# Expert stage: slot rows carry their token number, and expert outputs are scattered straight to token order instead of being gathered after the last block

A Trainium2 kernel in raw Bass, reviewed for correctness before it was run.

## The reference

~~~python
import numpy as np
import jax
import jax.numpy as jnp
def _softmax(x, axis=-1):
    return jax.nn.softmax(x, axis=axis)
def _gelu(x):
    return jax.nn.gelu(x, approximate=True)
def _silu(x):
    return jax.nn.silu(x)
def _sigmoid(x):
    return jax.nn.sigmoid(x)
def _layernorm(x, axis=-1, eps=1e-05):
    m = jnp.mean(x, axis=axis, keepdims=True)
    v = jnp.var(x, axis=axis, keepdims=True)
    return (x - m) / jnp.sqrt(v + eps)
def _scatter_add(tgt, idx, src, axis=0):
    return tgt.at[idx].add(src)
def _segment_sum(src, seg, n):
    return jax.ops.segment_sum(src, seg, n)
kernel_name = 'mk_hybrid_d1_jaxref_r8_8b538b'
def setup_inputs(seed: int=0):
    np.random.seed(seed)
    _w = jnp.asarray
    def _L0_attn_a_setup():
        import jax, jax.numpy as jnp
        import numpy as np
        B, T, C = (8, 256, 128)
        key = jax.random.key(seed)
        ks = jax.random.split(key, 5)
        x = jax.random.normal(ks[0], (B, T, C), dtype=jnp.float32)
        Wq = jax.random.normal(ks[1], (C, C), dtype=jnp.float32) * 0.01
        Wk = jax.random.normal(ks[2], (C, C), dtype=jnp.float32) * 0.01
        Wv = jax.random.normal(ks[3], (C, C), dtype=jnp.float32) * 0.01
        Wo = jax.random.normal(ks[4], (C, C), dtype=jnp.float32) * 0.01
        bo = jnp.zeros((C,), dtype=jnp.float32)
        return {'x': x, 'Wq': Wq, 'Wk': Wk, 'Wv': Wv, 'Wo': Wo, 'bo': bo}
    _L0_attn_a_in = _L0_attn_a_setup()
    def _L0_attn_b_setup():
        import jax, jax.numpy as jnp
        import numpy as np
        D_MODEL = 128
        N_HEADS = 16
        D_K = D_MODEL // N_HEADS
        key = jax.random.key(seed)
        ks = jax.random.split(key, 11)
        s = 1.0 / np.sqrt(D_MODEL)
        x = jax.random.normal(ks[0], (2, 256, D_MODEL), dtype=jnp.float32)
        Wq = jax.random.uniform(ks[1], (D_MODEL, D_MODEL), jnp.float32, -s, s)
        bq = jax.random.uniform(ks[2], (D_MODEL,), jnp.float32, -s, s)
        Wk = jax.random.uniform(ks[3], (D_MODEL, D_MODEL), jnp.float32, -s, s)
        bk = jax.random.uniform(ks[4], (D_MODEL,), jnp.float32, -s, s)
        Wv = jax.random.uniform(ks[5], (D_MODEL, D_MODEL), jnp.float32, -s, s)
        bv = jax.random.uniform(ks[6], (D_MODEL,), jnp.float32, -s, s)
        Wo = jax.random.uniform(ks[7], (D_MODEL, D_MODEL), jnp.float32, -s, s)
        bo = jax.random.uniform(ks[8], (D_MODEL,), jnp.float32, -s, s)
        gamma = jnp.ones((D_MODEL,), jnp.float32)
        beta = jnp.zeros((D_MODEL,), jnp.float32)
        return {'x': x, 'Wq': Wq, 'bq': bq, 'Wk': Wk, 'bk': bk, 'Wv': Wv, 'bv': bv, 'Wo': Wo, 'bo': bo, 'gamma': gamma, 'beta': beta}
    _L0_attn_b_in = _L0_attn_b_setup()
    def _L0_ffn_setup():
        import jax, jax.numpy as jnp
        import numpy as np
        B, S, DIM, FFN, E = (4, 256, 128, 512, 8)
        key = jax.random.key(seed)
        k0, k1, k2, k3 = jax.random.split(key, 4)
        scale = 0.02
        return {'hidden_states': jax.random.normal(k0, (B, S, DIM), jnp.float32), 'router_w': jax.random.normal(k1, (DIM, E), jnp.float32) * scale, 'router_b': jnp.zeros((E,), jnp.float32), 'w1': jax.random.normal(k2, (E, DIM, 2 * FFN), jnp.float32) * scale, 'w2': jax.random.normal(k3, (E, FFN, DIM), jnp.float32) * scale}
    _L0_ffn_in = _L0_ffn_setup()
    _d = {'L0_attn_a_x': _L0_attn_a_in['x'], 'L0_attn_a_Wq': _L0_attn_a_in['Wq'], 'L0_attn_a_Wk': _L0_attn_a_in['Wk'], 'L0_attn_a_Wv': _L0_attn_a_in['Wv'], 'L0_attn_a_Wo': _L0_attn_a_in['Wo'], 'L0_attn_a_bo': _L0_attn_a_in['bo'], 'L0_attn_b_Wq': _L0_attn_b_in['Wq'], 'L0_attn_b_bq': _L0_attn_b_in['bq'], 'L0_attn_b_Wk': _L0_attn_b_in['Wk'], 'L0_attn_b_bk': _L0_attn_b_in['bk'], 'L0_attn_b_Wv': _L0_attn_b_in['Wv'], 'L0_attn_b_bv': _L0_attn_b_in['bv'], 'L0_attn_b_Wo': _L0_attn_b_in['Wo'], 'L0_attn_b_bo': _L0_attn_b_in['bo'], 'L0_attn_b_gamma': _L0_attn_b_in['gamma'], 'L0_attn_b_beta': _L0_attn_b_in['beta'], 'L0_ffn_router_w': _L0_ffn_in['router_w'], 'L0_ffn_router_b': _L0_ffn_in['router_b'], 'L0_ffn_w1': _L0_ffn_in['w1'], 'L0_ffn_w2': _L0_ffn_in['w2']}
    _x0 = _d['L0_attn_a_x']
    _d['L0_attn_a_x'] = jax.random.normal(jax.random.fold_in(jax.random.key(seed), 1), (2, 1024, 128), dtype=_x0.dtype)
    del _x0
    return _d
def reference(L0_attn_a_x, L0_attn_a_Wq, L0_attn_a_Wk, L0_attn_a_Wv, L0_attn_a_Wo, L0_attn_a_bo, L0_attn_b_Wq, L0_attn_b_bq, L0_attn_b_Wk, L0_attn_b_bk, L0_attn_b_Wv, L0_attn_b_bv, L0_attn_b_Wo, L0_attn_b_bo, L0_attn_b_gamma, L0_attn_b_beta, L0_ffn_router_w, L0_ffn_router_b, L0_ffn_w1, L0_ffn_w2):
    def _L0_attn_a_ref(x, Wq, Wk, Wv, Wo, bo):
        import jax, jax.numpy as jnp
        import numpy as np
        B, T, C = (8, 256, 128)
        Bn, Tn, Cn = x.shape
        q = jnp.einsum('btc,dc->btd', x, Wq) * 0.1
        k = jnp.einsum('btc,dc->btd', x, Wk) * 0.1
        v = jnp.einsum('btc,dc->btd', x, Wv)
        att = jnp.einsum('bqd,bkd->bqk', q, k)
        rows = jnp.arange(Tn)
        mask = (rows[:, None] >= rows[None, :]).astype(x.dtype)
        att = att * mask - (1.0 - mask)
        att = att / (jnp.sum(att, axis=-1, keepdims=True) + 1e-05)
        y = jnp.einsum('bqk,bkd->bqd', att, v)
        y = jnp.einsum('btc,dc->btd', y, Wo) + bo
        return y
    def _L0_attn_b_ref(x, Wq, bq, Wk, bk, Wv, bv, Wo, bo, gamma, beta):
        import jax, jax.numpy as jnp
        import numpy as np
        D_MODEL = 128
        N_HEADS = 16
        D_K = D_MODEL // N_HEADS
        B, S, D = x.shape
        q = (x @ Wq + bq).reshape(B, S, N_HEADS, D_K).transpose(0, 2, 1, 3)
        k = (x @ Wk + bk).reshape(B, S, N_HEADS, D_K).transpose(0, 2, 1, 3)
        v = (x @ Wv + bv).reshape(B, S, N_HEADS, D_K).transpose(0, 2, 1, 3)
        scale = 1.0 / jnp.sqrt(jnp.float32(D_K))
        scores = jnp.einsum('bhqd,bhkd->bhqk', q, k) * scale
        attn = jax.nn.softmax(scores, axis=-1)
        context = jnp.einsum('bhqk,bhkd->bhqd', attn, v)
        context = context.transpose(0, 2, 1, 3).reshape(B, S, D)
        output = context @ Wo + bo
        y = x + output
        mu = jnp.mean(y, axis=-1, keepdims=True)
        var = jnp.mean(jnp.square(y - mu), axis=-1, keepdims=True)
        return (y - mu) * jax.lax.rsqrt(var + 1e-05) * gamma + beta
    def _L0_ffn_ref(hidden_states, router_w, router_b, w1, w2):
        import jax, jax.numpy as jnp
        import numpy as np
        B, S, DIM, FFN, E = (4, 256, 128, 512, 8)
        b, s, d = hidden_states.shape
        x = hidden_states.reshape(-1, d)
        logits = x @ router_w + router_b
        route = jax.nn.softmax(logits, axis=1)
        max_prob = jnp.max(route, axis=1, keepdims=True)
        max_ind = jnp.argmax(route, axis=1)
        out = jnp.zeros_like(x)
        num_experts = w1.shape[0]
        for e in range(num_experts):
            h = x @ w1[e]
            a, g = jnp.split(h, 2, axis=1)
            y = jax.nn.silu(a) * g @ w2[e]
            out = jnp.where((max_ind == e)[:, None], y, out)
        out = out * max_prob
        return out.reshape(b, s, d)
    x = L0_attn_a_x
    x = x + _L0_attn_a_ref(_layernorm(x, axis=-1), L0_attn_a_Wq, L0_attn_a_Wk, L0_attn_a_Wv, L0_attn_a_Wo, L0_attn_a_bo)
    x = x + _L0_ffn_ref(_layernorm(x, axis=-1), L0_ffn_router_w, L0_ffn_router_b, L0_ffn_w1, L0_ffn_w2)
    x = x + _L0_attn_b_ref(_layernorm(x, axis=-1), L0_attn_b_Wq, L0_attn_b_bq, L0_attn_b_Wk, L0_attn_b_bk, L0_attn_b_Wv, L0_attn_b_bv, L0_attn_b_Wo, L0_attn_b_bo, L0_attn_b_gamma, L0_attn_b_beta)
    x = x + _L0_ffn_ref(_layernorm(x, axis=-1), L0_ffn_router_w, L0_ffn_router_b, L0_ffn_w1, L0_ffn_w2)
    return x
_drawn_inputs = setup_inputs
def setup_inputs(seed=0):
    import zlib
    import numpy as np
    out = dict(_drawn_inputs(seed))
    spreads = {'L0_attn_a_bo': (0.0, 0.1),
     'L0_attn_b_gamma': (1.0, 0.2),
     'L0_attn_b_beta': (0.0, 0.1),
     'L0_ffn_router_b': (0.0, 0.8)}
    factors = {'L0_attn_a_Wq': 8.0,
     'L0_attn_a_Wk': 7.315,
     'L0_attn_a_Wv': 8.0,
     'L0_attn_a_Wo': 8.0,
     'L0_attn_b_Wq': 8.0,
     'L0_attn_b_bq': 8.0,
     'L0_attn_b_Wk': 8.0,
     'L0_attn_b_bk': 8.0,
     'L0_attn_b_Wv': 3.238,
     'L0_attn_b_bv': 3.436,
     'L0_ffn_router_w': 8.0,
     'L0_ffn_w1': 8.0,
     'L0_ffn_w2': 8.0}
    for name, (base, spread) in spreads.items():
        noise = np.random.default_rng([zlib.crc32(name.encode()), seed]).standard_normal(out[name].shape)
        drawn = base * np.exp(spread * noise) if base else spread * noise
        out[name] = jnp.asarray(drawn.astype(out[name].dtype))
    for name, factor in factors.items():
        out[name] = (out[name] * factor).astype(out[name].dtype)
    return out
~~~

## The kernel before

This version passed the check below.

Parts that the change does not touch are left out, as marked.

~~~python
from contextlib import ExitStack
import concourse.bass as bass
from concourse import mybir
F32 = mybir.dt.float32
BF16 = mybir.dt.bfloat16
I32 = mybir.dt.int32
ACT = mybir.ActivationFunctionType
ALU = mybir.AluOpType
AX_X = mybir.AxisListType.X
P = 128
BATCH, SEQ = 2, 1024
NT = BATCH * SEQ // P
CH = SEQ // P
LN_EPS = 1e-5
EXPERTS, FFN = 8, 512
FJ = FFN // P
BLOCKS = NT + EXPERTS - 1
HEADS, DK = 16, 8
HG = 4
QH = 512
PARTS = 3
PRODUCTS = [(a, b) for a in range(PARTS) for b in range(PARTS - a)]
PROWS = len(PRODUCTS) * DK
SHIFT_ROW = 2 * PROWS
ROWS = SHIFT_ROW + PARTS
SCALE = (1.0 / DK) ** 0.5
HGROUPS = HEADS // HG
UNITS = BATCH * SEQ // QH
KT = SEQ // P
QT = QH // P
def constants():
    import numpy as np
    p = np.arange(P)
    e = np.arange(EXPERTS)
    rows = [
        np.eye(P),
        (p[:, None] < p[None, :]),
        np.tile(EXPERTS - e, (P, 1)),
        np.tile(P * np.arange(NT), (P, 1)),
        np.tile((e[None, :] <= e[:, None]).reshape(1, -1), (P, 1)),
        np.tile(np.arange(BLOCKS), (P, 1)),
    ]
    return np.ascontiguousarray(np.concatenate(rows, axis=1).astype(np.float32))
CONST_COLS = 2 * P + EXPERTS + NT + EXPERTS * EXPERTS + BLOCKS
def hybrid_layer(nc, x, a_wq, a_wk, a_wv, a_wo, a_bo, b_wq, b_bq, b_wk, b_bk, b_wv, b_bv, b_wo, b_bo,
                 b_gamma, b_beta, router_w, router_b, w1, w2, consts, out):
    with ExitStack() as ctx:
        def sb(name, shape, dt=F32):
            return ctx.enter_context(nc.sbuf_tensor(name, shape, dt))
        scope = [ctx]
        used = []
        def sem(name):
            used.append(scope[-1].enter_context(nc.semaphore(name)))
            return used[-1]
        def own(stack):
            return lambda name, shape, dt=F32: stack.enter_context(nc.sbuf_tensor(name, shape, dt))
        def dram(name, shape, dt):
            return nc.dram_tensor(name, shape, dt, kind="Internal").ap()
        psum = ctx.enter_context(nc.psum_tensor("psum", [P, 8, 512], F32))
        banks = [psum[:, n, :] for n in range(8)]
        X = sb("X", [P, NT, P])
        H = sb("H", [P, NT, P])
        work = sb("work", [P, NT, P])
        tab = sb("tab", [P, CONST_COLS])
        ident = tab[:, 0:P]
        before = tab[:, P:2 * P]
        at = 2 * P
        rank_rev = tab[:, at:at + EXPERTS]
        at += EXPERTS
        thresholds = tab[:, at:at + NT]
        at += NT
        upto = tab[:, at:at + EXPERTS * EXPERTS]
        at += EXPERTS * EXPERTS
        block_no = tab[:, at:at + BLOCKS]
        ident_bf = sb("ident_bf", [P, P], BF16)
        before_bf = sb("before_bf", [P, P], BF16)
        ones_bf = sb("ones_bf", [P, P], BF16)
        neg_ones = sb("neg_ones", [P, P])
        zero_pad = sb("zero_pad", [P, P])
        w1_sb = sb("w1_sb", [P, EXPERTS, 2 * FFN])
        w2_sb = sb("w2_sb", [P, EXPERTS, FJ, P])
        rw_sb = sb("rw_sb", [P, EXPERTS])
        rb_sb = sb("rb_sb", [P, EXPERTS])
        abo_sb = sb("abo_sb", [P, P])
        bw_sb = sb("bw_sb", [P, 4, P])
        bcol = sb("bcol", [P, 2])
        brow = sb("brow", [P, 4, P])
        stats = sb("stats", [P, NT, 6])
        mean = sb("mean", [P, NT])
        var = sb("var", [P, NT])
        rstd = sb("rstd", [P, NT])
        ln_a = sb("ln_a", [P, NT])
        ln_b = sb("ln_b", [P, NT])
        const_in = sem("const_in")
        w1_in, w2_in, bw_in = sem("w1_in"), sem("w2_in"), sem("bw_in")
        pad_in = sem("pad_in")
        scattered = sem("scattered")
        gathered = [sem(f"gathered{g}") for g in range(4)]
        slots_dram = dram("slots", [BLOCKS * P, P], F32)
        ys_dram = dram("ys", [BLOCKS * P, P], F32)
        qd = dram("q_parts", [len(PRODUCTS), BATCH * P, SEQ], BF16)
        kd = dram("k_parts", [len(PRODUCTS), BATCH * P, SEQ], BF16)
        def tile_of(t, i):
            return t[:, bass.ds(i, 1), :].rearrange("p a b -> p (a b)")
        def linker(eng, done):
            count = [0]
            def link(ins):
                count[0] += 1
                ins.then_inc(done, 1)
                eng.wait_ge(done, count[0])
            return link
        def norm_stats(dve, link, src, stats_done, var_ready, std_ready):
# ... lines 113 to 115 left out
            link(dve.tensor_tensor(mean[:], stats[:, :, 1], stats[:, :, 4], ALU.add))
            link(dve.tensor_scalar(mean[:], mean[:], 0.5, None, ALU.mult))
            link(dve.tensor_tensor(ln_a[:], stats[:, :, 1], stats[:, :, 4], ALU.subtract))
            link(dve.scalar_tensor_tensor(ln_a[:], ln_a[:], 0.25, ln_a[:], ALU.mult, ALU.mult))
            link(dve.tensor_tensor(ln_b[:], stats[:, :, 2], stats[:, :, 5], ALU.add))
            link(dve.scalar_tensor_tensor(var[:], ln_b[:], 1.0 / P, ln_a[:], ALU.mult, ALU.add))
            dve.tensor_scalar(var[:], var[:], LN_EPS, None, ALU.add).then_inc(var_ready, 1)
            dve.wait_ge(std_ready, 1)
            link(dve.reciprocal(rstd[:], ln_a[:]))
# ... lines 125 to 133 left out
        def linear_attention(sb):
            VX = P + 1
# ... lines 136 to 148 left out
            acc = sb("acc", [P, BATCH, CH, VX])
            tail = sb("tail", [P, BATCH, CH, VX])
            later = sb("later", [P, BATCH, CH, VX])
            rden = sb("rden", [P, NT])
            x_in, aw_in = sem("a_x_in"), sem("a_w_in")
            cast_done = sem("a_cast")
            wT_done, wT_copied, wp_done, wp_copied = (sem(f"a_{n}") for n in ("wT", "wTc", "wp", "wpc"))
            link_d, stats_done, var_ready, std_ready = (sem(f"a_{n}") for n in ("link", "stats", "var", "std"))
            hn_ready, t_done, hT_ready, g_done, v_done = (sem(f"a_{n}") for n in ("hn", "t", "hT", "g", "v"))
            gT_ready, vx_ready, s_done, sT_ready, sTm_ready = (sem(f"a_{n}") for n in ("gT", "vx", "s", "sT", "sTm"))
            bd_done, o_done, o_stored, state_ready, ones_ready = (
                sem(f"a_{n}") for n in ("bd", "o", "os", "state", "ones"))
            fin, zero_ready = sem("a_fin"), sem("a_zero")
            with nc.Block() as block:
                @block.sync
                def _(sp):
                    xt = x.rearrange("b (t p) c -> p (b t) c", p=P)
                    sp.dma_start(X[:], xt).then_inc(x_in, 16)
                    sp.dma_start(tab[:], consts).then_inc(const_in, 16)
                    for n, w in enumerate((a_wq, a_wk, a_wv, a_wo)):
                        sp.dma_start(aw[:, n, :], w).then_inc(aw_in, 16)
                    sp.dma_start(abo_sb[:], a_bo.partition_broadcast(P)).then_inc(aw_in, 16)
                    sp.dma_start(rw_sb[:], router_w).then_inc(bw_in, 16)
                    sp.dma_start(rb_sb[:], router_b.partition_broadcast(P)).then_inc(bw_in, 16)
                    for n, w in enumerate((b_wq, b_wk, b_wv, b_wo)):
                        sp.dma_start(bw_sb[:, n, :], w).then_inc(bw_in, 16)
                    for n, v in enumerate((b_bq, b_bk)):
                        sp.dma_start(bcol[:, n:n + 1], v.rearrange("(c o) -> c o", o=1)).then_inc(bw_in, 16)
                    for n, v in enumerate((b_bv, b_bo, b_gamma, b_beta)):
                        sp.dma_start(brow[:, n, :], v.partition_broadcast(P)).then_inc(bw_in, 16)
                    sp.wait_ge(zero_ready, 1)
                    sp.dma_start(slots_dram.rearrange("(n p) c -> p n c", p=P),
                                 zero_pad[:].unsqueeze(1).broadcast_to([P, BLOCKS, P])).then_inc(pad_in, 16)
                    sp.dma_start(w1_sb[:], w1.rearrange("e c n -> c e n")).then_inc(w1_in, 16)
                    sp.dma_start(w2_sb[:], w2.rearrange("e (j p) c -> p e j c", p=P)).then_inc(w2_in, 16)
                @block.gpsimd
                def _(pool):
                    pool.memset(zero_pad[:], 0.0).then_inc(zero_ready, 1)
                    pool.memset(neg_ones[:], -1.0)
                    pool.memset(ones_bf[:], 1.0)
                    pool.memset(vx[:], 1.0).then_inc(ones_ready, 1)
                    pool.wait_ge(x_in, 16)
                    pool.wait_ge(cast_done, 4)
                    with pool.Fori(0, CH) as i:
                        for b in range(BATCH):
                            n = i * 2 + b + 1
                            pool.wait_ge(sT_ready, n)
                            pool.tensor_tensor(sTm[:, b, :], sT[:, b, :], keep_less_1[:], ALU.add
                                               ).then_inc(sTm_ready, 1)
                @block.vector
                def _(dve):
                    link = linker(dve, link_d)
                    dve.wait_ge(const_in, 16)
                    dve.tensor_copy(ident_bf[:], ident).then_inc(cast_done, 1)
                    dve.tensor_copy(before_bf[:], before).then_inc(cast_done, 1)
                    link(dve.tensor_tensor(keep[:], before, ident, ALU.add))
                    dve.tensor_scalar(keep_less_1[:], keep[:], 1.0, None, ALU.subtract).then_inc(cast_done, 2)
                    for b in range(BATCH):
                        dve.memset(state[:, b, :], 0.0).then_inc(state_ready, 1)
# ... lines 208 to 210 left out
                    with dve.Fori(0, CH) as i:
                        for b in range(BATCH):
                            t = i + b * CH
                            dve.tensor_scalar(hn[:, b, :], tile_of(X, t), mean[:, bass.ds(t, 1)],
                                              rstd[:, bass.ds(t, 1)], ALU.subtract, ALU.mult
                                              ).then_inc(hn_ready, 1)
                        for b in range(BATCH):
# ... lines 218 to 223 left out
                        for b in range(BATCH):
                            n = i * 2 + b + 1
                            dve.wait_ge(bd_done, n)
                            dve.tensor_copy(tail[:, b, bass.ds(i, 1), :].rearrange("p a c -> p (a c)"),
                                            banks[4 * b + 3][:, 0:VX]).then_inc(fin, 1)
                        for b in range(BATCH):
                            n = i * 2 + b + 1
                            dve.wait_ge(o_done, n)
                            dve.tensor_copy(acc[:, b, bass.ds(i, 1), :].rearrange("p a c -> p (a c)"),
                                            banks[4 * b + 1][:, 0:VX]).then_inc(o_stored, 1)
                            dve.tensor_tensor(state[:, b, :], banks[4 * b + 3][:, VX:2 * VX],
                                              state[:, b, :], ALU.add).then_inc(state_ready, 1)
                    dve.wait_ge(fin, BATCH * CH)
                    dve.wait_ge(o_stored, BATCH * CH)
                    link(dve.memset(later[:, :, CH - 1, :], 0.0))
# ... lines 239 to 242 left out
                    link(dve.tensor_tensor(accf, accf, later[:].rearrange("p b c v -> p (b c) v"), ALU.add))
                    link(dve.tensor_scalar(rden[:], accf[:, :, P], 1e-5, None, ALU.add))
                    link(dve.reciprocal(rden[:], rden[:]))
                    link(dve.tensor_tensor(work[:], accf[:, :, 0:P], rden[:].unsqueeze(2).broadcast_to([P, NT, P]),
                                           ALU.mult))
                    link(dve.tensor_tensor(work[:], work[:], abo_sb[:].unsqueeze(1).broadcast_to([P, NT, P]),
                                           ALU.add))
                    link(dve.tensor_tensor(X[:], X[:], work[:], ALU.add))
                @block.scalar
                def _(act):
# ... lines 253 to 266 left out
                def _(pe):
                    pe.wait_ge(const_in, 16)
                    pe.wait_ge(aw_in, 16 * 5)
                    pe.transpose(banks[0][:, 0:P], aw[:, 3, :], ident).then_inc(wT_done, 1)
                    pe.matmul(banks[1][:, 0:P], aw[:, 0, :], aw[:, 1, :], start=True, stop=True)
                    pe.wait_ge(wT_copied, 1)
# ... lines 273 to 276 left out
                    with pe.Fori(0, CH) as i:
                        for b in range(BATCH):
                            pe.wait_ge(hn_ready, i * 2 + b + 1)
                            pe.transpose(banks[4 * b][:, 0:P], hn[:, b, :], ident).then_inc(t_done, 1)
                        for b in range(BATCH):
                            n = i * 2 + b + 1
# ... lines 283 to 297 left out
                        for b in range(BATCH):
# ... lines 299 to 301 left out
                            pe.matmul(banks[4 * b + 1][:, 0:VX], sTm[:, b, :], vx[:, b, :],
                                      start=False, stop=True).then_inc(o_done, 1)
        slot_i = sb("slot_i", [P, NT], I32)
        prob = sb("prob", [P, NT])
        def experts(layer, own_sb):
            tag = f"f{layer}"
            def sb(name, shape, dt=F32):
                return own_sb(f"{tag}_{name}", shape, dt)
# ... lines 310 to 312 left out
            onehot = sb("onehot", [P, NT, EXPERTS])
            onehot_bf = sb("onehot_bf", [P, NT, EXPERTS], BF16)
            top = sb("top", [P, NT])
            slot_f = sb("slot_f", [P, NT])
            cnt = sb("cnt", [P, EXPERTS])
            cmp16 = sb("cmp16", [P, EXPERTS, NT])
            nblk = sb("nblk", [P, EXPERTS])
            cmp8 = sb("cmp8", [P, EXPERTS, EXPERTS])
            ends = sb("ends", [P, EXPERTS])
            cmpb = sb("cmpb", [1, BLOCKS, EXPERTS])
            owner_f = sb("owner_f", [1, BLOCKS])
            owner = sb("owner", [1, BLOCKS], I32)
            xin = sb("xin", [P, 2, P])
            xT = sb("xT", [P, 2, P])
            up = sb("up", [P, 2, FFN])
            gated = sb("gated", [P, 2, FFN])
            gatedT = sb("gatedT", [P, 2, FFN])
            yout = sb("yout", [P, 2, P])
            link_d, stats_done, var_ready, std_ready, h_ready = (
                sem(f"{tag}_{n}") for n in ("link", "stats", "var", "std", "h"))
            t_done, t_copied, l_done, e_in, e_done, oh_ready, r_done, slots_ready = (
                sem(f"{tag}_{n}") for n in ("t", "tc", "l", "ei", "e", "oh", "r", "slot"))
            xin_ready = [sem(f"{tag}_xin{s}") for s in range(2)]
            y_out = [sem(f"{tag}_yout{s}") for s in range(2)]
            xt_done, xT_ready, up_done, up_ready, gated_ready, gt_done, gT_ready, y_done, y_ready = (
                sem(f"{tag}_{n}") for n in ("xt", "xT", "up", "upr", "gat", "gt", "gTr", "y", "yr"))
            def steps(eng, body):
                for n in range(2):
                    body(n, n, 0)
                with eng.Fori(1, BLOCKS // 2 - 1) as i:
                    for k in range(2):
                        body(i * 2 + k, k, i)
                for n in range(BLOCKS // 2 * 2 - 2, BLOCKS + 2):
                    body(n, n % 2, n // 2)
            def inside(n, lo=0):
                return not isinstance(n, int) or lo <= n < BLOCKS
            with nc.Block() as block:
                @block.vector
                def _(dve):
# ... lines 352 to 356 left out
                    link(dve.tensor_tensor(logit[:], banks[2][:, 0:NT * EXPERTS].rearrange("p (t e) -> p t e", t=NT),
                                           rb_sb[:].unsqueeze(1).broadcast_to([P, NT, EXPERTS]), ALU.add))
                    link(dve.tensor_reduce(top[:], logit[:], AX_X, ALU.max))
                    topb = top[:].unsqueeze(2).broadcast_to([P, NT, EXPERTS])
                    revb = rank_rev.unsqueeze(1).broadcast_to([P, NT, EXPERTS])
                    dve.tensor_tensor(rt_a[:], logit[:], topb, ALU.subtract).then_inc(e_in, 1)
                    link(dve.tensor_tensor(onehot[:], logit[:], topb, ALU.is_equal))
                    link(dve.tensor_tensor(onehot[:], onehot[:], revb, ALU.mult))
                    link(dve.tensor_reduce(slot_f[:], onehot[:], AX_X, ALU.max))
                    link(dve.tensor_tensor(onehot[:], revb, slot_f[:].unsqueeze(2).broadcast_to([P, NT, EXPERTS]),
                                           ALU.is_equal))
                    dve.tensor_copy(onehot_bf[:], onehot[:]).then_inc(oh_ready, 1)
# ... lines 369 to 372 left out
                    link(dve.tensor_reduce(cnt[:], banks[4][:, 0:NT * EXPERTS].rearrange("p (t e) -> p e t", t=NT),
                                           AX_X, ALU.add))
                    link(dve.tensor_tensor(cmp16[:], cnt[:].unsqueeze(2).broadcast_to([P, EXPERTS, NT]),
                                           thresholds.unsqueeze(1).broadcast_to([P, EXPERTS, NT]), ALU.is_gt))
                    link(dve.tensor_reduce(nblk[:], cmp16[:], AX_X, ALU.add))
                    link(dve.tensor_tensor(cmp8[:], nblk[:].unsqueeze(1).broadcast_to([P, EXPERTS, EXPERTS]),
                                           upto.rearrange("p (a b) -> p a b", a=EXPERTS), ALU.mult))
                    link(dve.tensor_reduce(ends[:], cmp8[:], AX_X, ALU.add))
                    link(dve.tensor_tensor(cmpb[:], ends[0:1, :].unsqueeze(1).broadcast_to([1, BLOCKS, EXPERTS]),
                                           block_no[0:1, :].unsqueeze(2).broadcast_to([1, BLOCKS, EXPERTS]),
                                           ALU.is_le))
                    link(dve.tensor_reduce(owner_f[:], cmpb[:], AX_X, ALU.add))
                    link(dve.tensor_scalar(owner[:], owner_f[:], float(EXPERTS - 1), None, ALU.min))
                    link(dve.tensor_tensor(ends[:], ends[:], nblk[:], ALU.subtract))
                    link(dve.tensor_scalar(ends[:], ends[:], float(P), None, ALU.mult))
                    link(dve.tensor_tensor(rt_a[:], banks[3][:, 0:NT * EXPERTS].rearrange("p (t e) -> p t e", t=NT),
                                           ends[:].unsqueeze(1).broadcast_to([P, NT, EXPERTS]), ALU.add))
                    link(dve.tensor_tensor(rt_a[:], rt_a[:], onehot[:], ALU.mult))
                    link(dve.tensor_reduce(slot_f[:], rt_a[:], AX_X, ALU.add))
                    dve.tensor_copy(slot_i[:], slot_f[:]).then_inc(slots_ready, 1)
                    def step(n, s, stored):
                        if inside(n + 1):
                            dve.wait_ge(xt_done, n + 2)
                            dve.tensor_copy(xT[:, 1 - s, :], banks[5][:, 0:P]).then_inc(xT_ready, 1)
                        if inside(n):
                            dve.wait_ge(up_ready, n + 1)
                            dve.tensor_tensor(gated[:, s, :], banks[2 * s + 1][:], up[:, s, :], ALU.mult
                                              ).then_inc(gated_ready, 1)
                        if inside(n - 2):
                            dve.wait_ge(y_done, n - 1)
                            if inside(n - 2, 2):
                                dve.wait_ge(y_out[s], (stored - 1) * 16)
                            dve.tensor_copy(yout[:, s, :], banks[6][:, 0:P]).then_inc(y_ready, 1)
                    dve.wait_ge(xt_done, 1)
                    dve.tensor_copy(xT[:, 0, :], banks[5][:, 0:P]).then_inc(xT_ready, 1)
                    steps(dve, step)
                    for g in range(4):
                        dve.wait_ge(gathered[g], 16 * 4 * (layer + 1))
                        for t in range(4 * g, 4 * g + 4):
                            dve.scalar_tensor_tensor(X[:, t, :], work[:, t, :], prob[:, t:t + 1], X[:, t, :],
                                                     ALU.mult, ALU.add).then_inc(x_done, 1)
                @block.scalar
                def _(act):
                    norm_sqrt(act, var_ready, std_ready)
                    for g in range(NT // 4):
                        act.wait_ge(t_done, g + 1)
                        act.activation(hT_g[:, g % 2, :], banks[g % 2][:], ACT.Copy).then_inc(t_copied, 1)
                    act.wait_ge(e_in, 1)
                    act.activation(rt_a[:], rt_a[:], ACT.Exp).then_inc(e_done, 1)
                    def step(n, s, stored):
                        if inside(n):
                            act.wait_ge(up_done, n + 1)
                            act.activation(up[:, s, :], banks[2 * s][:], ACT.Silu).then_inc(up_ready, 1)
                        if inside(n - 1):
                            act.wait_ge(gt_done, n)
                            act.activation(gatedT[:, 1 - s, :], banks[4][:], ACT.Copy).then_inc(gT_ready, 1)
                    steps(act, step)
                @block.tensor
                def _(pe):
# ... lines 432 to 440 left out
                    for g in range(NT // 4):
                        pe.wait_ge(h_ready, 4 * g + 4)
                        for k in range(4):
                            last = pe.transpose(banks[g % 2][:, k * P:(k + 1) * P], H[:, 4 * g + k, :], ident)
                        last.then_inc(t_done, 1)
                        if g:
# ... lines 447 to 451 left out
                    pe.matmul(banks[3][:, 0:NT * EXPERTS], before_bf[:], ohf, start=True, stop=False)
                    for t in range(NT - 1):
                        last = pe.matmul(banks[3][:, (t + 1) * EXPERTS:NT * EXPERTS], ones_bf[:],
                                         onehot_bf[:, t:t + 1, :].broadcast_to([P, NT - 1 - t, EXPERTS]),
                                         start=False, stop=(t == NT - 2))
                    last.then_inc(r_done, 1)
                    pe.wait_ge(w1_in, 16)
                    pe.wait_ge(w2_in, 16)
                    def expert_of(n):
                        return pe.value_load(owner[0:1, bass.ds(n, 1)], min_val=0, max_val=EXPERTS - 1)
                    def enter(s, use):
                        pe.wait_ge(xin_ready[s], use * 16)
                        pe.transpose(banks[5][:, 0:P], xin[:, s, :], ident).then_inc(xt_done, 1)
                    def step(n, s, stored):
                        if inside(n):
                            e = expert_of(n)
                            pe.wait_ge(xT_ready, n + 1)
                            for half in range(2):
                                last = pe.matmul(banks[2 * s + half][:], xT[:, s, :],
                                                 w1_sb[:, bass.ds(e, 1), half * FFN:(half + 1) * FFN]
                                                 .rearrange("p a n -> p (a n)"), start=True, stop=True)
                            last.then_inc(up_done, 1)
                        if inside(n + 1):
                            enter(1 - s, stored + 1 + s)
                        if inside(n - 1):
                            pe.wait_ge(gated_ready, n)
                            if inside(n - 1, 1):
                                pe.wait_ge(gT_ready, n - 1)
                            for j in range(FJ):
                                last = pe.transpose(banks[4][:, j * P:(j + 1) * P],
                                                    gated[:, 1 - s, j * P:(j + 1) * P], ident)
                            last.then_inc(gt_done, 1)
                        if inside(n - 2):
                            e = expert_of(n - 2)
                            pe.wait_ge(gT_ready, n - 1)
                            if inside(n - 2, 1):
                                pe.wait_ge(y_ready, n - 2)
                            for j in range(FJ):
                                last = pe.matmul(banks[6][:, 0:P], gatedT[:, s, j * P:(j + 1) * P],
                                                 w2_sb[:, bass.ds(e, 1), j, :].rearrange("p a n -> p (a n)"),
                                                 start=(j == 0), stop=(j == FJ - 1))
                            last.then_inc(y_done, 1)
                    enter(0, 1)
                    steps(pe, step)
                @block.gpsimd
                def _(pool):
                    pool.wait_ge(pad_in, 16)
                    pool.wait_ge(slots_ready, 1)
                    pool.wait_ge(h_ready, NT)
                    for t in range(NT):
                        pool.indirect_dma_start(slots_dram, bass.IndirectOffsetOnAxis(slot_i[:, t:t + 1], 0),
                                                H[:, t, :], None).then_inc(scattered, 16)
                    pool.wait_ge(y_out[0], 16 * (BLOCKS - BLOCKS // 2))
                    pool.wait_ge(y_out[1], 16 * (BLOCKS // 2))
                    for t in range(NT):
                        pool.indirect_dma_start(work[:, t, :], None, ys_dram,
                                                bass.IndirectOffsetOnAxis(slot_i[:, t:t + 1], 0)
                                                ).then_inc(gathered[t // 4], 16)
                @block.sync
                def _(sp):
                    sp.wait_ge(scattered, 16 * NT * (layer + 1))
                    for s in range(2):
                        sp.dma_start(xin[:, s, :], slots_dram[s * P:(s + 1) * P, :]).then_inc(xin_ready[s], 16)
                    def step(n, s, stored):
                        if inside(n + 2):
                            sp.wait_ge(xt_done, n + 1)
                            sp.dma_start(xin[:, s, :], slots_dram[bass.ds((n + 2) * P, P), :]
                                         ).then_inc(xin_ready[s], 16)
                        if inside(n - 2):
                            sp.wait_ge(y_ready, n - 1)
                            sp.dma_start(ys_dram[bass.ds((n - 2) * P, P), :], yout[:, s, :]).then_inc(y_out[s], 16)
                    steps(sp, step)
        def softmax_attention(stack):
            sb = own(stack)
            ctxb = sb("ctxb", [P, NT, P])
            vall = sb("vall", [P, BATCH, KT, P])
            hT_g = sb("b_hT", [P, 2, 4 * P])
            qst = sb("qst", [P, UNITS, HG, QH], BF16)
            kst = sb("kst", [P, BATCH, 2, SEQ], BF16)
            parts = sb("parts", [P, 2, 2, PARTS, QH], BF16)
            q_in = [sem(f"q_in{s}") for s in range(UNITS)]
            k_in = [sem(f"k_in{b}") for b in range(BATCH)]
            qsrc = qd.rearrange("m (g pair r d) t -> m g pair r d t", pair=2, r=2, d=DK)
            ksrc = kd.rearrange("m (g pair r d) t -> m g pair r d t", pair=2, r=2, d=DK)
            LOADS = 4
            parts_out = [[sem(f"b_out{o}{s}") for s in range(2)] for o in range(2)]
            def stored(sp, b):
                for o in range(2):
                    for s in range(2):
                        sp.wait_ge(parts_out[o][s], 16 * PARTS * (b + 1))
            def load_q(sp, i, s):
                b, t0 = s // 2, s % 2 * QH
                for pair in range(2):
                    for r in range(2):
                        sp.dma_start(qst[PROWS * r:PROWS * (r + 1), s, 2 * pair + r, :],
                                     qsrc[:, bass.ds(i + b * HGROUPS, 1), pair, r, :, t0:t0 + QH]
                                     .rearrange("m g d t -> m (g d) t")).then_inc(q_in[s], 16)
            def load_k(sp, i, b):
                for pair in range(2):
                    for r in range(2):
                        sp.dma_start(kst[PROWS * r:PROWS * (r + 1), b, pair, :],
                                     ksrc[:, bass.ds(i + b * HGROUPS, 1), pair, r, :, :]
                                     .rearrange("m g d t -> m (g d) t")).then_inc(k_in[b], 16)
            def project(sb):
# ... lines 556 to 562 left out
                NG = NT // 4
                with nc.Block() as block:
# ... lines 565 to 571 left out
                    def _(dve):
# ... lines 573 to 586 left out
                        for n in range(2 * NG):
# ... lines 588 to 591 left out
                            if n % 2:
                                dve.wait_ge(v_done, g + 1)
                                dve.tensor_tensor(vall[:, g // 2, g % 2 * 4:g % 2 * 4 + 4, :],
                                                  banks[4 + 3 * (g % 2)].rearrange("p (t c) -> p t c", t=4),
                                                  brow[:, 0:1, :].broadcast_to([P, 4, P]), ALU.add
                                                  ).then_inc(v_ready, 1)
                        low(2 * NG - 1)
# ... lines 599 to 628 left out
                    def _(pe):
                        def turn(g):
                            pe.wait_ge(h_ready, 4 * g + 4)
                            for k in range(4):
                                last = pe.transpose(banks[g % 2][:, k * P:(k + 1) * P], H[:, 4 * g + k, :], ident)
                            last.then_inc(t_done, 1)
                        turn(0)
# ... lines 636 to 653 left out
                    def _(sp):
                        def store(n):
# ... lines 656 to 659 left out
                            for part in range(PARTS):
                                times = PARTS - part
                                dst = (qd, kd)[o][m:m + times, b * P:(b + 1) * P, t0:t0 + QH]
                                src = (parts[:, o, g % 2, part:part + 1, :].broadcast_to([P, times, QH]) if o == 0
                                       else parts[:, o, g % 2, 0:times, :])
                                sp.dma_start(dst.rearrange("m c t -> c m t"), src).then_inc(parts_out[o][g % 2], 16)
# ... lines 666 to 675 left out
            def attend(sb):
# ... lines 677 to 691 left out
                ACT_RING, DVE_RING, VALUE_BANK = 3, 2, banks[7]
                MAX_TILES = QT * HG
                PER_STEP = MAX_TILES // KT
                PER_UNIT = KT * HG + 1
# ... lines 696 to 716 left out
                closing = [("values", UNITS - 1, KT - 1, 0), ("context", UNITS - 1, 0, 0), ("turn", UNITS - 1, 0, 0)]
                def numbered(work, to_act, to_dve):
                    out, scored = [], {}
                    start = to_act
# ... lines 721 to 735 left out
                GROUP_ACT, GROUP_DVE = act_end - to_act, dve_end - to_dve
# ... lines 737 to 739 left out
                closing, _, _ = numbered(closing, act_end, dve_end)
                def in_group(work, i, repeat=1):
                    for kind, s, a, j, place in work:
                        size, ring = ((GROUP_DVE, DVE_RING) if kind in ("max", "turn") else (GROUP_ACT, ACT_RING))
# ... lines 744 to 919 left out
            def output():
                link_d, stats_done, var_ready, std_ready = (sem(f"o_{n}") for n in ("link", "stats", "var", "std"))
                t_done, t_copied, p_done, y_ready, n_ready = (sem(f"o_{n}") for n in ("t", "tc", "p", "y", "n"))
                NG = NT // 4
                with nc.Block() as block:
                    @block.vector
                    def _(dve):
                        link = linker(dve, link_d)
                        for g in range(NG):
                            dve.wait_ge(p_done, g + 1)
                            dve.tensor_tensor(work[:, 4 * g:4 * g + 4, :],
                                              banks[2 + g % 2].rearrange("p (t c) -> p t c", t=4),
                                              H[:, 4 * g:4 * g + 4, :], ALU.add).then_inc(y_ready, 1)
                        dve.wait_ge(y_ready, NG)
                        norm_stats(dve, link, work, stats_done, var_ready, std_ready)
                        for t in range(NT):
                            normed(dve, H[:, t, :], work[:, t, :], t).then_inc(n_ready, 1)
                        dve.wait_ge(n_ready, NT)
                        link(dve.tensor_tensor(H[:], H[:], brow[:, 2:3, :].broadcast_to([P, NT, P]), ALU.mult))
# ... lines 939 to 947 left out
                    def _(pe):
# ... lines 949 to 953 left out
                        for g in range(NG):
# ... lines 955 to 957 left out
                            if g >= 2:
                                pe.wait_ge(y_ready, g - 1)
                            for k in range(4):
                                last = pe.matmul(banks[2 + g % 2][:, k * P:(k + 1) * P],
# ... lines 962 to 993 left out
_INS = ["L0_attn_a_x", "L0_attn_a_Wq", "L0_attn_a_Wk", "L0_attn_a_Wv", "L0_attn_a_Wo", "L0_attn_a_bo",
# ... lines 995 to 997 left out
def kernel(**inputs):
# ... lines 999 to 1004 left out
    args = [nc.dram_tensor(name, a.shape, mybir.dt.from_np(a.dtype), kind="ExternalInput").ap()
            for name, a in arrays.items()]
    out = nc.dram_tensor("out", inputs["L0_attn_a_x"].shape, F32, kind="ExternalOutput").ap()
# ... lines 1008 to 1011 left out
~~~

## The change

Each row sent to the expert slots gains a 129th column holding its token number, and unused slots are pre-filled with numbers of spare rows. The vector engine turns that column into an index tile, and the Pool queue scatters each finished expert block directly into token order in `ys_dram` while later blocks are still computing. The sixteen indirect gathers at the end become four plain loads into `work`. Each layer gets its own pre-filled slot buffer, so the second layer starts from clean padding.

~~~diff
--- before.py
+++ after.py
@@ -38,11 +38,14 @@
         np.tile(EXPERTS - e, (P, 1)),
         np.tile(P * np.arange(NT), (P, 1)),
         np.tile((e[None, :] <= e[:, None]).reshape(1, -1), (P, 1)),
         np.tile(np.arange(BLOCKS), (P, 1)),
+        p[:, None] + P * np.arange(NT)[None, :],
+        p[:, None] + P * (NT + np.arange(BLOCKS))[None, :],
     ]
     return np.ascontiguousarray(np.concatenate(rows, axis=1).astype(np.float32))
-CONST_COLS = 2 * P + EXPERTS + NT + EXPERTS * EXPERTS + BLOCKS
+CONST_COLS = 2 * P + EXPERTS + NT + EXPERTS * EXPERTS + BLOCKS + NT + BLOCKS
+ROW = P + 1
 def hybrid_layer(nc, x, a_wq, a_wk, a_wv, a_wo, a_bo, b_wq, b_bq, b_wk, b_bk, b_wv, b_bv, b_wo, b_bo,
                  b_gamma, b_beta, router_w, router_b, w1, w2, consts, out):
     with ExitStack() as ctx:
         def sb(name, shape, dt=F32):
@@ -58,9 +61,10 @@
             return nc.dram_tensor(name, shape, dt, kind="Internal").ap()
         psum = ctx.enter_context(nc.psum_tensor("psum", [P, 8, 512], F32))
         banks = [psum[:, n, :] for n in range(8)]
         X = sb("X", [P, NT, P])
-        H = sb("H", [P, NT, P])
+        rows = sb("rows", [P, NT, ROW])
+        H = rows[:, :, 0:P]
         work = sb("work", [P, NT, P])
         tab = sb("tab", [P, CONST_COLS])
         ident = tab[:, 0:P]
         before = tab[:, P:2 * P]
@@ -71,13 +75,17 @@
         at += NT
         upto = tab[:, at:at + EXPERTS * EXPERTS]
         at += EXPERTS * EXPERTS
         block_no = tab[:, at:at + BLOCKS]
+        at += BLOCKS
+        token_no = tab[:, at:at + NT]
+        at += NT
+        empty_no = tab[:, at:at + BLOCKS]
         ident_bf = sb("ident_bf", [P, P], BF16)
         before_bf = sb("before_bf", [P, P], BF16)
         ones_bf = sb("ones_bf", [P, P], BF16)
         neg_ones = sb("neg_ones", [P, P])
-        zero_pad = sb("zero_pad", [P, P])
+        empty = sb("empty", [P, BLOCKS, ROW])
         w1_sb = sb("w1_sb", [P, EXPERTS, 2 * FFN])
         w2_sb = sb("w2_sb", [P, EXPERTS, FJ, P])
         rw_sb = sb("rw_sb", [P, EXPERTS])
         rb_sb = sb("rb_sb", [P, EXPERTS])
@@ -94,11 +102,11 @@
         const_in = sem("const_in")
         w1_in, w2_in, bw_in = sem("w1_in"), sem("w2_in"), sem("bw_in")
         pad_in = sem("pad_in")
         scattered = sem("scattered")
-        gathered = [sem(f"gathered{g}") for g in range(4)]
-        slots_dram = dram("slots", [BLOCKS * P, P], F32)
-        ys_dram = dram("ys", [BLOCKS * P, P], F32)
+        y_out = [sem(f"y_out{s}") for s in range(2)]
+        slots_dram = [dram(f"slots{n}", [BLOCKS * P, ROW], F32) for n in range(2)]
+        ys_dram = dram("ys", [(NT + BLOCKS) * P, P], F32)
         qd = dram("q_parts", [len(PRODUCTS), BATCH * P, SEQ], BF16)
         kd = dram("k_parts", [len(PRODUCTS), BATCH * P, SEQ], BF16)
         def tile_of(t, i):
             return t[:, bass.ds(i, 1), :].rearrange("p a b -> p (a b)")
@@ -157,9 +165,9 @@
             hn_ready, t_done, hT_ready, g_done, v_done = (sem(f"a_{n}") for n in ("hn", "t", "hT", "g", "v"))
             gT_ready, vx_ready, s_done, sT_ready, sTm_ready = (sem(f"a_{n}") for n in ("gT", "vx", "s", "sT", "sTm"))
             bd_done, o_done, o_stored, state_ready, ones_ready = (
                 sem(f"a_{n}") for n in ("bd", "o", "os", "state", "ones"))
-            fin, zero_ready = sem("a_fin"), sem("a_zero")
+            fin, empty_ready = sem("a_fin"), sem("a_empty")
             with nc.Block() as block:
                 @block.sync
                 def _(sp):
                     xt = x.rearrange("b (t p) c -> p (b t) c", p=P)
@@ -175,19 +183,23 @@
                     for n, v in enumerate((b_bq, b_bk)):
                         sp.dma_start(bcol[:, n:n + 1], v.rearrange("(c o) -> c o", o=1)).then_inc(bw_in, 16)
                     for n, v in enumerate((b_bv, b_bo, b_gamma, b_beta)):
                         sp.dma_start(brow[:, n, :], v.partition_broadcast(P)).then_inc(bw_in, 16)
-                    sp.wait_ge(zero_ready, 1)
-                    sp.dma_start(slots_dram.rearrange("(n p) c -> p n c", p=P),
-                                 zero_pad[:].unsqueeze(1).broadcast_to([P, BLOCKS, P])).then_inc(pad_in, 16)
+                    sp.wait_ge(empty_ready, 2)
+                    for slots in slots_dram:
+                        sp.dma_start(slots.rearrange("(n p) c -> p n c", p=P), empty[:]).then_inc(pad_in, 16)
                     sp.dma_start(w1_sb[:], w1.rearrange("e c n -> c e n")).then_inc(w1_in, 16)
                     sp.dma_start(w2_sb[:], w2.rearrange("e (j p) c -> p e j c", p=P)).then_inc(w2_in, 16)
                 @block.gpsimd
                 def _(pool):
-                    pool.memset(zero_pad[:], 0.0).then_inc(zero_ready, 1)
+                    pool.memset(empty[:], 0.0).then_inc(empty_ready, 1)
                     pool.memset(neg_ones[:], -1.0)
                     pool.memset(ones_bf[:], 1.0)
                     pool.memset(vx[:], 1.0).then_inc(ones_ready, 1)
+                    pool.wait_ge(const_in, 16)
+                    pool.tensor_copy(rows[:, :, P], token_no)
+                    pool.wait_ge(empty_ready, 1)
+                    pool.tensor_copy(empty[:, :, P], empty_no).then_inc(empty_ready, 1)
                     pool.wait_ge(x_in, 16)
                     pool.wait_ge(cast_done, 4)
                     with pool.Fori(0, CH) as i:
                         for b in range(BATCH):
@@ -321,9 +333,10 @@
             ends = sb("ends", [P, EXPERTS])
             cmpb = sb("cmpb", [1, BLOCKS, EXPERTS])
             owner_f = sb("owner_f", [1, BLOCKS])
             owner = sb("owner", [1, BLOCKS], I32)
-            xin = sb("xin", [P, 2, P])
+            xin = sb("xin", [P, 2, ROW])
+            dest = sb("dest", [P, BLOCKS], I32)
             xT = sb("xT", [P, 2, P])
             up = sb("up", [P, 2, FFN])
             gated = sb("gated", [P, 2, FFN])
             gatedT = sb("gatedT", [P, 2, FFN])
@@ -332,9 +345,11 @@
                 sem(f"{tag}_{n}") for n in ("link", "stats", "var", "std", "h"))
             t_done, t_copied, l_done, e_in, e_done, oh_ready, r_done, slots_ready = (
                 sem(f"{tag}_{n}") for n in ("t", "tc", "l", "ei", "e", "oh", "r", "slot"))
             xin_ready = [sem(f"{tag}_xin{s}") for s in range(2)]
-            y_out = [sem(f"{tag}_yout{s}") for s in range(2)]
+            dest_ready = sem(f"{tag}_dest")
+            y_in = [sem(f"{tag}_y_in{g}") for g in range(NT // 4)]
+            Y_USES = (BLOCKS - BLOCKS // 2, BLOCKS // 2)
             xt_done, xT_ready, up_done, up_ready, gated_ready, gt_done, gT_ready, y_done, y_ready = (
                 sem(f"{tag}_{n}") for n in ("xt", "xT", "up", "upr", "gat", "gt", "gTr", "y", "yr"))
             def steps(eng, body):
                 for n in range(2):
@@ -393,22 +408,24 @@
                     def step(n, s, stored):
                         if inside(n + 1):
                             dve.wait_ge(xt_done, n + 2)
                             dve.tensor_copy(xT[:, 1 - s, :], banks[5][:, 0:P]).then_inc(xT_ready, 1)
+                            dve.tensor_copy(dest[:, bass.ds(n + 1, 1)], xin[:, 1 - s, P:ROW]).then_inc(dest_ready, 1)
                         if inside(n):
                             dve.wait_ge(up_ready, n + 1)
                             dve.tensor_tensor(gated[:, s, :], banks[2 * s + 1][:], up[:, s, :], ALU.mult
                                               ).then_inc(gated_ready, 1)
                         if inside(n - 2):
                             dve.wait_ge(y_done, n - 1)
                             if inside(n - 2, 2):
-                                dve.wait_ge(y_out[s], (stored - 1) * 16)
+                                dve.wait_ge(y_out[s], (stored - 1 + layer * Y_USES[s]) * 16)
                             dve.tensor_copy(yout[:, s, :], banks[6][:, 0:P]).then_inc(y_ready, 1)
                     dve.wait_ge(xt_done, 1)
                     dve.tensor_copy(xT[:, 0, :], banks[5][:, 0:P]).then_inc(xT_ready, 1)
+                    dve.tensor_copy(dest[:, 0:1], xin[:, 0, P:ROW]).then_inc(dest_ready, 1)
                     steps(dve, step)
-                    for g in range(4):
-                        dve.wait_ge(gathered[g], 16 * 4 * (layer + 1))
+                    for g in range(NT // 4):
+                        dve.wait_ge(y_in[g], 16)
                         for t in range(4 * g, 4 * g + 4):
                             dve.scalar_tensor_tensor(X[:, t, :], work[:, t, :], prob[:, t:t + 1], X[:, t, :],
                                                      ALU.mult, ALU.add).then_inc(x_done, 1)
                 @block.scalar
@@ -460,9 +477,9 @@
                     def expert_of(n):
                         return pe.value_load(owner[0:1, bass.ds(n, 1)], min_val=0, max_val=EXPERTS - 1)
                     def enter(s, use):
                         pe.wait_ge(xin_ready[s], use * 16)
-                        pe.transpose(banks[5][:, 0:P], xin[:, s, :], ident).then_inc(xt_done, 1)
+                        pe.transpose(banks[5][:, 0:P], xin[:, s, 0:P], ident).then_inc(xt_done, 1)
                     def step(n, s, stored):
                         if inside(n):
                             e = expert_of(n)
                             pe.wait_ge(xT_ready, n + 1)
@@ -494,34 +511,36 @@
                     enter(0, 1)
                     steps(pe, step)
                 @block.gpsimd
                 def _(pool):
-                    pool.wait_ge(pad_in, 16)
+                    pool.wait_ge(pad_in, 16 * (layer + 1))
                     pool.wait_ge(slots_ready, 1)
                     pool.wait_ge(h_ready, NT)
                     for t in range(NT):
-                        pool.indirect_dma_start(slots_dram, bass.IndirectOffsetOnAxis(slot_i[:, t:t + 1], 0),
-                                                H[:, t, :], None).then_inc(scattered, 16)
-                    pool.wait_ge(y_out[0], 16 * (BLOCKS - BLOCKS // 2))
-                    pool.wait_ge(y_out[1], 16 * (BLOCKS // 2))
-                    for t in range(NT):
-                        pool.indirect_dma_start(work[:, t, :], None, ys_dram,
-                                                bass.IndirectOffsetOnAxis(slot_i[:, t:t + 1], 0)
-                                                ).then_inc(gathered[t // 4], 16)
+                        pool.indirect_dma_start(slots_dram[layer], bass.IndirectOffsetOnAxis(slot_i[:, t:t + 1], 0),
+                                                rows[:, t, :], None).then_inc(scattered, 16)
+                    for n in range(BLOCKS):
+                        pool.wait_ge(y_ready, n + 1)
+                        pool.indirect_dma_start(ys_dram, bass.IndirectOffsetOnAxis(dest[:, n:n + 1], 0),
+                                                yout[:, n % 2, :], None).then_inc(y_out[n % 2], 16)
                 @block.sync
                 def _(sp):
                     sp.wait_ge(scattered, 16 * NT * (layer + 1))
                     for s in range(2):
-                        sp.dma_start(xin[:, s, :], slots_dram[s * P:(s + 1) * P, :]).then_inc(xin_ready[s], 16)
+                        sp.dma_start(xin[:, s, :], slots_dram[layer][s * P:(s + 1) * P, :]).then_inc(xin_ready[s], 16)
                     def step(n, s, stored):
                         if inside(n + 2):
                             sp.wait_ge(xt_done, n + 1)
-                            sp.dma_start(xin[:, s, :], slots_dram[bass.ds((n + 2) * P, P), :]
+                            sp.wait_ge(dest_ready, n + 1)
+                            sp.dma_start(xin[:, s, :], slots_dram[layer][bass.ds((n + 2) * P, P), :]
                                          ).then_inc(xin_ready[s], 16)
-                        if inside(n - 2):
-                            sp.wait_ge(y_ready, n - 1)
-                            sp.dma_start(ys_dram[bass.ds((n - 2) * P, P), :], yout[:, s, :]).then_inc(y_out[s], 16)
                     steps(sp, step)
+                    for s in range(2):
+                        sp.wait_ge(y_out[s], 16 * Y_USES[s] * (layer + 1))
+                    for g in range(NT // 4):
+                        sp.dma_start(work[:, 4 * g:4 * g + 4, :],
+                                     ys_dram[4 * g * P:4 * (g + 1) * P, :].rearrange("(t p) c -> p t c", p=P)
+                                     ).then_inc(y_in[g], 16)
         def softmax_attention(stack):
             sb = own(stack)
             ctxb = sb("ctxb", [P, NT, P])
             vall = sb("vall", [P, BATCH, KT, P])
~~~

## The check

The check is the build for the chip, then a run in the instruction-level simulator with its race detector on. The run must end, and the outputs must be finite and agree with the reference within bounds. The ways it can end:

A. it passes
B. a data race: two accesses to the same memory (SBUF, PSUM or DRAM) that nothing orders, a PSUM bank conflict among them
C. a semaphore race: a wait that different increments can meet, or an increment or clear that is not ordered with a wait and can change what the wait sees
D. deadlock or hang: instructions wait on each other for ever, whether the build finds the cycle, the simulator stops, or the run times out
E. NaN or inf turns up in an output or on the way
F. wrong values: finite, but they differ from the reference by more than the check allows
G. a read of memory that was never written or still holds another tile's data, or an access out of bounds
H. the build refuses the kernel: no space, an operand or instruction that the hardware rules do not allow, or a check of the builder such as low-precision accumulation
I. the chip stops the program with an error

## The review, before the run

**Padding and `pad_in`.** This place deserves the least trust. The old code had one pad DMA and one wait of 16. Now `for slots in slots_dram:` issues two DMAs back to back, each with `.then_inc(pad_in, 16)`, and nothing waits between them.

Pool waits with `pool.wait_ge(pad_in, 16 * (layer + 1))`. In layer 1 that is 32, the full total, which is sound. In layer 0 it is 16 out of 32. That value can come from the first DMA, the second, or a mix of their sixteen per-engine increments.

The Trainium skill, "DMA: Bandwidth & Descriptors", says completion is not FIFO per issuing engine. It also says two DMAs in flight on one semaphore can satisfy a wait before the first has landed. Layer 0 then scatters into `slots_dram[0]`, which the first pad DMA may still be writing.

No visible line closes this. SP goes on to the `w1_sb` and `w2_sb` loads without waiting on `pad_in`, and no other `pad_in` wait is visible. Elapsed time during linear attention is not an ordering. Elsewhere the kernel splits DMAs in flight over separate semaphores (`gathered[g]`, now `y_in[g]`, `xin_ready[s]`, `parts_out[o][s]`) or waits for the total (`aw_in` at `16 * 5`).

**`empty` and the token column.** The memset increments `empty_ready` to 1. Pool waits for 1, copies `empty_no`, and increments to 2. SP waits for 2. `const_in` is waited for before `tab` is read. The copy into `rows[:, :, P]` has no increment of its own. It precedes the copy that does, and the chain runs through SP and `pad_in` back to Pool. Safe, with the same reliance on engine order as the existing `ones_bf` memset.

**`xin` and `dest`.** DVE reads column P after `xt_done >= n + 2`. PE raised that after waiting for `xin_ready`, so the load has landed. Block m leaves `dest_ready` at m+1. SP loads block n+2 over block n only after `dest_ready >= n + 1`. Safe. No cycle appears, because DVE copies `dest` at the head of its step.

**`dest` into Pool.** Pool waits for `y_ready >= n + 1`. DVE raises that at step n+2, three steps after it wrote `dest` column n. Safe.

**`yout` and `y_out`.** Slot 0 serves 12 blocks and slot 1 serves 11, matching `Y_USES`. For block m = n-2, DVE needs m//2 = `stored - 1` earlier stores, plus `layer * Y_USES[s]`. The next DMA on a slot is issued only after DVE waited for the previous one, so these partial counts are unambiguous. SP's final waits are 192 and 176 in layer 0, and 384 and 352 in layer 1.

**`ys_dram`.** Tokens map to rows 0..2047 and empty slots to 2048..4991, all unique, within (16+23)*128 = 4992 rows. Every row read back is written once per layer. The `(t p) c -> p t c` load matches `p + P * t`. DVE waits for every `y_in[g]` before the layer ends, so layer 1 reuse is ordered.

**Loop trips.** `steps` runs n = 0, 1, then 2..19, then 20..24. The loop's largest load is block 21 and the tail loads block 22. No index passes 22.

**Shapes and dtypes.** `CONST_COLS` grows by 39 and the slices follow the concatenation order. Values up to 4991 are exact in fp32. `H` becomes a strided view. Every visible use indexes it by tile or takes all of it. An unseen flattening of `H` would fail the build.

**Space.** `empty` costs 23*129*4 = 11,868 bytes per partition against 512 before. Global tensors come to about 94 KB and the visible softmax-attention tensors to about 57 KB. The tiles in `attend` are not visible, so some space risk remains.

**Numerics.** Expert arithmetic is unchanged, and each token's row arrives in `work` as before.

Chances: A 0.25, B 0.09, C 0.54, D 0.02, E 0.01, F 0.02, G 0.02, H 0.05, I 0.00.

Forecast: C

## The result

The version failed with a semaphore race.

~~~text
SemaphoreRace: Pool (I-1232) waits for semaphore $104 pad_in >= 16, which can be met by SP (I-72) (incremented it to 16) and also by SP (I-73) (incremented it to 32): on hardware the wait may pass after either.
~~~

## The repair

A later version passed the same check. Against the failing version:

~~~diff
--- before.py
+++ after.py
@@ -506,19 +506,19 @@
                             for j in range(FJ):
                                 last = pe.matmul(banks[6][:, 0:P], gatedT[:, s, j * P:(j + 1) * P],
                                                  w2_sb[:, bass.ds(e, 1), j, :].rearrange("p a n -> p (a n)"),
                                                  start=(j == 0), stop=(j == FJ - 1))
                             last.then_inc(y_done, 1)
                     enter(0, 1)
                     steps(pe, step)
                 @block.gpsimd
                 def _(pool):
-                    pool.wait_ge(pad_in, 16 * (layer + 1))
+                    pool.wait_ge(pad_in, 16 * 2)
                     pool.wait_ge(slots_ready, 1)
                     pool.wait_ge(h_ready, NT)
                     for t in range(NT):
                         pool.indirect_dma_start(slots_dram[layer], bass.IndirectOffsetOnAxis(slot_i[:, t:t + 1], 0),
                                                 rows[:, t, :], None).then_inc(scattered, 16)
                     for n in range(BLOCKS):
                         pool.wait_ge(y_ready, n + 1)
                         pool.indirect_dma_start(ys_dram, bass.IndirectOffsetOnAxis(dest[:, n:n + 1], 0),
                                                 yout[:, n % 2, :], None).then_inc(y_out[n % 2], 16)
~~~

## Why

**The fault.** `pad_in` used to count one DMA. The change makes it count two, both issued by SP in one loop:

`for slots in slots_dram:`
`sp.dma_start(slots.rearrange("(n p) c -> p n c", p=P), empty[:]).then_inc(pad_in, 16)`

SP waits for `empty_ready` once before the loop and for nothing between the two trips. Both transfers can therefore be in flight together, and `pad_in` ends at 32.

The consumer was changed to `pool.wait_ge(pad_in, 16 * (layer + 1))`. In layer 1 that is 32, the full total, and only both transfers together can reach it. In layer 0 it is 16, half of the total. That threshold treats the first 16 as meaning that `slots_dram[0]` is filled.

**How the message arises.** The two loop trips are the only increments of `pad_in` visible in the kernel, and the message names two SP instructions. I-72 brought the value to 16 and I-73 brought it to 32, so in code order they are the first trip (`slots_dram[0]`) and the second (`slots_dram[1]`). The wait for `>= 16` by I-1232 is the layer 0 one, since the layer 1 wait asks for 32.

No wait stands between the two DMAs, and `pad_in` counts the per-engine increments of both. The second's early per-engine increments can make up part of the 16 before the first has landed. Pool then goes on to scatter into `slots_dram[0]`, whose padding may still be arriving. The tool reports that the wait is ambiguous: "on hardware the wait may pass after either."

**What does not close it.** After the two pads SP goes on to the `w1_sb` and `w2_sb` loads. No wait on `pad_in` is visible between the pads and Pool's wait. The linear attention block takes time, but elapsed time is not an ordering. The waits on `slots_ready` and `h_ready` that follow on Pool concern the slot numbers and the rows in `H`, not the pads.

**The repair.** One line changes: `pool.wait_ge(pad_in, 16 * 2)`. In layer 1 the value is 32 as before, so only layer 0 behaves differently. With two increments of 16 in all, 32 is reached only when both transfers are complete, so their order no longer matters.

This is a cure. The layer 0 scatter now follows the whole fill of both buffers. The cost is that layer 0 also waits for the padding of `slots_dram[1]`, which it does not use. One semaphore per slot buffer would also give each layer an exact wait (not run).

The rest of the change stays as it was in the version that passed: the 129-column rows, `dest`, the scatter into `ys_dram`, the `y_out` totals, and the loads on `y_in`. None of it caused this failure.

**Not settled.** The report shows that the wait is ambiguous. It does not show a run in which the pads finished in the wrong order or in which an output came out wrong.

## On a chip

It could do harm on a chip: the Trainium skill, "DMA: Bandwidth & Descriptors", says DMAs from one issuing engine need not complete in order, and that two in flight on one semaphore can satisfy a wait before the first has landed. By the code, a late pad write could then replace a scattered token row with zeros and a spare row number; if that happens before the row's block is loaded into `xin`, the token's row in `ys_dram` would not be written in that layer. The pads are issued long before the layer 0 scatter, and nothing shown measures how likely the overlap is.

## The review in hindsight

The review was right. The deciding step was to count both sides of `pad_in`: two increments of 16 from the loop against a layer 0 wait of "16 out of 32". It then asked which DMA could supply that 16, and it refused to accept elapsed time: "Elapsed time during linear attention is not an ordering."

It also separated this partial wait from the partial waits on `y_out`. Those it found unambiguous because the next DMA on a slot is issued only after DVE has waited for the previous one. The repaired version kept them unchanged and passed, which supports the distinction.

## What to carry to other kernels

When a change turns one DMA into several on the same semaphore, recount every wait on it: a threshold below the total does not by itself say which transfer has landed. Where a partial count must stand for certain earlier transfers, check that no later DMA on that semaphore is issued until all of those have been waited for. Otherwise wait for the full total, or give each transfer its own semaphore.
